# A change to a kernel

A Trainium2 kernel in raw Bass. Each change is traced through the code before it is run; then its result is given, and at the end why.

## The inputs

The reference program's inputs, by name, type and shape:

~~~text
x: float32 [8, 512, 512]
itok_B_0_15: int32 [8]
itok_B_34_63: int32 [8]
fside_Bx16xSxS_0: float32 [8, 16, 512, 512]
itok_B_0_7: int32 [8]
condB_dt: float32 [8]
mask_Bx1xSxS_bk0: bool [8, 1, 512, 512]
L0_cond_down_W: float32 [128, 512]
L0_cond_down_b: float32 [128]
L0_cond_up_W: float32 [512, 128]
L0_cond_up_b: float32 [512]
L0_cond_expert_W: float32 [16, 128, 128]
L0_cond_expert_b: float32 [16, 128]
L0_cond_domain_emb: float32 [16, 128]
L0_cond_ln_gamma: float32 [512]
L0_cond_ln_beta: float32 [512]
L1_cond_W_ada: float32 [512, 1024]
L1_cond_b_ada: float32 [1024]
L1_cond_Wq: float32 [512, 512]
L1_cond_bq: float32 [512]
L1_cond_Wk: float32 [512, 512]
L1_cond_bk: float32 [512]
L1_cond_Wv: float32 [512, 512]
L1_cond_bv: float32 [512]
L1_cond_Wo: float32 [512, 512]
L1_cond_bo: float32 [512]
L1_cond_W1: float32 [512, 2048]
L1_cond_b1: float32 [2048]
L1_cond_W2: float32 [2048, 512]
L1_cond_b2: float32 [512]
L1_cond_g2: float32 [512]
L1_cond_beta2: float32 [512]
L2_cond_Wi: float32 [8, 512, 2048]
L2_cond_bi: float32 [8, 2048]
L2_cond_Wo: float32 [8, 2048, 512]
L2_cond_bo: float32 [8, 512]
L2_cond_gamma: float32 [8, 512]
L2_cond_beta: float32 [8, 512]
L3_cond_A_grid: float32 [2, 512, 512]
L3_cond_B_grid: float32 [3, 512, 512]
~~~

## The kernel

This version passes the check below. Parts that the changes do not touch are left out, as marked.

~~~python
import math
from contextlib import ExitStack
import numpy as np
import concourse.bass as bass
from concourse import mybir
ALU = mybir.AluOpType
ACT = mybir.ActivationFunctionType
F32 = mybir.dt.float32
F16 = mybir.dt.float16
BF16 = mybir.dt.bfloat16
I32 = mybir.dt.int32
U8 = mybir.dt.uint8
LINKS_A = 18
LINKS_B = 134
P = 128
B, S, D = 8, 512, 512
T = S // P
C = D // P
# ... lines 19 to 22 left out
NF = FF // P
NE2 = 8
WS = 256.0
# ... lines 26 to 30 left out
    def __init__(self, order, unsignalled=(), preceding=None):
        self.uses = [0] * 8
        self.place = {}
        last = {bank: key for key, bank in preceding or order}
        self.first, seen = {}, set()
        for key, bank in order:
# ... lines 37 to 71 left out
def attention_slots(final):
    order, ring = [], 0
# ... lines 74 to 81 left out
        for key in keys:
# ... lines 83 to 88 left out
def weight_pieces(a):
    w1 = [(a["W1"][c * P:(c + 1) * P, half * 1024:(half + 1) * 1024], (c, half)) for half in range(2) for c in range(C)]
    w2 = [(a["W2"][k * P:(k + 2) * P, :].rearrange("(k p) n -> p k n", p=P), k) for k in range(0, NF, 2)]
# ... lines 92 to 103 left out
def attention_order(final):
    order = [(("q", 0), 4), (("k", 0), 5), (("v", 0), 6), (("v", 1), 7)]
# ... lines 106 to 110 left out
def attention_pass(nc, a, ada_rows, x2_dram, sh):
    stage, late, stage_in, cols, cols_in = sh["stage"], sh["late"], sh["stage_in"], sh["cols"], sh["cols_in"]
    x1T, x1T_split, w_hi, w_split, x2_out = sh["hT"], sh["hT_split"], sh["w_hi"], sh["w_split"], sh["x2_out"]
    banks = Banks(attention_order(False), ("ctx",))
    banks_final = Banks(attention_order(True), ("ctx",), attention_order(False))
    with ExitStack() as ctx:
        def sb(name, shape, dt):
            return ctx.enter_context(nc.sbuf_tensor(name, shape, dt))
        def sem(name):
            return ctx.enter_context(nc.semaphore(name))
# ... lines 121 to 124 left out
        ident = sb("ident", [P, P], F32)
# ... lines 126 to 141 left out
        xT = [sb(f"xT_{h}", [P, C, S], F16) for h in ("hi", "lo")]
# ... lines 143 to 180 left out
        psum = sh["psum"]
        full = [sem(f"bank{i}_full") for i in range(8)]
# ... lines 183 to 214 left out
        g_split = sem("g_split")
# ... lines 216 to 237 left out
        carrier = sem("wait_carrier")
# ... lines 239 to 254 left out
        def place(it, key):
            return (banks_final if is_final(it) else banks).place[key]
        def claim(pe, it, key):
            bank, _, last = place(it, key)
            signal, per, k = read_by(last)
            if last[0] == "S":
                k += last[1] * T
            if last[0] == "T":
                k += last[1] * T // 2
            first = (banks_final if is_final(it) else banks).first[key]
            pe.wait_ge(signal, base.get(signal, 0) + it * per + (0 if first else k + 1))
            return psum[bank]
        def arrived(eng, it, key):
            bank, before, _ = place(it, key)
            eng.wait_ge(full[bank], it * banks.uses[bank] + before + 1)
            return psum[bank]
        def full_of(it, key):
            return full[place(it, key)[0]]
# ... lines 273 to 408 left out
                l0_tile(pool, it, ("xT", C - 1))
# ... lines 410 to 454 left out
        def _(pe):
            begin(pe, "tensor")
            pe.wait_ge(ident_set, 3)
            def three(out, w, x, first, last):
                pe.matmul(out, w[0], x[0], start=first, stop=False)
                pe.matmul(out, w[0], x[1], start=False, stop=False)
                return pe.matmul(out, w[1], x[0], start=False, stop=last)
# ... lines 462 to 465 left out
            def l0_products(it, key):
# ... lines 467 to 479 left out
                if name == "expert":
                    pe.wait_ge(expert_ready, q + 1)
                    pe.wait_ge(g_split, q + 1)
# ... lines 483 to 486 left out
                mm.then_inc(first_full if it is None else full_of(it, key), 1)
# ... lines 488 to 518 left out
            def sequence(it):
                def project(key):
# ... lines 521 to 524 left out
                    if key == ("q", 0):
# ... lines 526 to 532 left out
                        mm.then_inc(full_of(it, key), 1)
# ... lines 534 to 541 left out
                    mm.then_inc(full_of(it, key), 1)
                def spread(g):
# ... lines 544 to 547 left out
                    mm.then_inc(full_of(it, ("R", g)), 1)
                def scores(u):
# ... lines 550 to 559 left out
                    for i in range(4):
                        rows = slice(HD * i, HD * i + HD)
                        pe.matmul(psum[i][:, :], q32[rows, g, j * P:(j + 1) * P], k32[rows, g, :],
                                  start=i < 2, stop=True).then_inc(full[i], 1)
                def values(v, kb):
                    g = v // 2
                    if kb == 0:
# ... lines 567 to 569 left out
                        for half in range(2):
                            pe.wait_ge(pT_ready[half], 1 + it * (HT // 2) + 4 * v + 4)
# ... lines 572 to 578 left out
                def turn(u, i):
# ... lines 580 to 584 left out
                    mm.then_inc(full_of(it, ("T", u, i)), 1)
                def out_products(c):
# ... lines 587 to 589 left out
                    for t in range(T):
# ... lines 591 to 594 left out
                        if c == C - 1:
                            mm.then_inc(full_of(it, ("wo", t)), 1)
# ... lines 597 to 624 left out
                if is_final(it):
                    for n in range(AHEAD):
                        for c in range(C):
                            if n == 0:
                                pe.wait_ge(x1T_split, (it + 2) * C)
                                pe.wait_ge(w_split, c + 1)
# ... lines 631 to 637 left out
        def _(act):
            begin(act, "scalar")
            def l0_part(it, key):
                q = before_it(it)
                if key[0] == "xT":
                    bank = l0_tile(act, it, key)
                    act.activation(xT[0][:, key[1], :], bank[:, :], ACT.Copy).then_inc(x_hi, 1)
                if key[0] == "x1T":
                    bank = l0_tile(act, it, key)
                    act.activation(x1T[0][:, key[1], :], bank[:, :], ACT.Copy).then_inc(x1_hi, 1)
# ... lines 648 to 651 left out
                if key[0] == "expert":
                    act.wait_ge(expert_ready, q + 1)
                    act.wait_ge(g_split, q + 1)
# ... lines 655 to 662 left out
            def weight_hi(i):
                hi = WEIGHTS[i][1][0]
                act.wait_ge(raw_in[i], 16)
                act.activation(weight_view(hi), raw_view(i, hi), ACT.Copy, scale=WS).then_inc(weights_hi, 1)
# ... lines 667 to 682 left out
            for i, plus in ((0, 1.0), (1, 0.0)):
                act.wait_ge(ada_full, i + 1)
                act.activation(rows[:, i * D:(i + 1) * D], psum[6 + i][0:B, :], ACT.Identity, bias=plus).then_inc(rows_ready, 1)
# ... lines 686 to 688 left out
            def sequence(it):
                def take(key):
# ... lines 691 to 695 left out
                    elif name == "v":
                        bank = arrived(act, it, key)
                        act.activation(v32[:, m, :], bank[:, :], ACT.Copy, scale=1.0 / WS).then_inc(v32_ready, 1)
                    elif name == "R":
# ... lines 700 to 703 left out
                        act.activation(rinv_T[:, :], bank[:, :], ACT.Copy).then_inc(rinv_T_ready, 1)
# ... lines 705 to 709 left out
                def context_hi(g):
                    act.wait_ge(ctx_ready, 1 + it * G + g + 1)
                    act.activation(xT[0][:, g, :], ctx32[:, :], ACT.Identity, bias=bv[:, g:g + 1]).then_inc(ctx_hi, 1)
                def evacuate(u, i):
                    bank = arrived(act, it, ("T", u, i))
                    act.wait_ge(pv_done, 1 + it * (NQ // 2) + max(0, u // 2 - 1))
                    act.activation(pT[:, (u // 2) % 2, i, :, (u % 2) * P:(u % 2 + 1) * P],
                                   bank[:, :].rearrange("p (t q) -> p t q", t=T), ACT.Copy).then_inc(pT_ready[1], 1)
# ... lines 718 to 743 left out
                if is_final(it):
                    for i in range(C):
                        act.wait_ge(stage_in[i], 16)
                        act.activation(sh["w1"][0][:, i, 0:2 * D], stage[:, i, :], ACT.Copy, scale=WS).then_inc(w_hi, 1)
# ... lines 748 to 754 left out
        def _(dve):
# ... lines 756 to 763 left out
            dve.sem_inc(x2_ready, T)
# ... lines 765 to 788 left out
            def weight_lo(i):
                hi, lo = WEIGHTS[i][1]
                dve.wait_ge(weights_hi, i + 1)
                dve.scalar_tensor_tensor(out=weight_view(lo), in0=raw_view(i, hi), scalar=WS, in1=weight_view(hi),
                                         op0=ALU.mult, op1=ALU.subtract).then_inc(weights_split, 1)
            def l0_part(link, it, part):
# ... lines 795 to 807 left out
                if name == "xT":
                    bank = psum[FIRST_BANK[part] if it is None else place(it, part)[0]]
                    dve.wait_ge(x_hi, q * C + i + 1)
                    dve.tensor_tensor(xT[1][:, i, :], bank[:, :], xT[0][:, i, :], ALU.subtract).then_inc(xT_split, 1)
                if name in ("g", "e"):
                    dve.wait_ge(hid_ready, q * 2 + (1 if name == "g" else 2))
                    link(dve.tensor_copy(hT[0], hid32[:, :]))
                    dve.tensor_tensor(hT[1], hid32[:, :], hT[0], ALU.subtract)\
                        .then_inc(g_split if name == "g" else e_split, 1)
                if name == "y":
                    bank = l0_tile(dve, it, ("up", i))
# ... lines 819 to 821 left out
                if name in ("stats0", "stats1"):
# ... lines 823 to 827 left out
                    dve.sem_inc(carrier, 1)
                    dve.bn_aggr(mv[:, i, :], stats[:, i, :]).then_inc(stats_ready, 1)
                if name == "x1T":
                    bank = psum[FIRST_BANK[part] if it is None else place(it, part)[0]]
                    dve.wait_ge(x1_hi, q * C + i + 1)
                    dve.tensor_tensor(x1T[1][:, i, :], bank[:, :], x1T[0][:, i, :], ALU.subtract).then_inc(x1T_split, 1)
# ... lines 834 to 844 left out
            def stats_first(ready):
# ... lines 846 to 850 left out
                dve.sem_inc(carrier, 1)
                for t in range(T):
                    dve.bn_aggr(mv[:, t, :], stats[:, t, :]).then_inc(stats_ready, 1)
            def rstd_first(which):
                dve.wait_ge(stats_ready, which * T + T)
                dve.sem_inc(carrier, 1)
                link(dve.tensor_scalar(var[:, :], mv[:, :, 1], 1e-5, None, ALU.add))
                rsqrt_steps(dve, link, var[:, :], rstd[:, :], newt[:, :], rstd[:, :].bitcast(I32), var[:, :].bitcast(I32))
                dve.sem_inc(rstd_ready, 1)
            def norm_first(which, tiles):
                times, plus = ((ln_g[:, :], ln_b[:, :]), (ada[:, 0, :], ada[:, 1, :]))[which]
                for t in tiles:
                    links[0] += 1
                    dve.scalar_tensor_tensor(out=xin[:, t, :], in0=xin[:, t, :], scalar=mv[:, t, 0:1], in1=times,
                                             op0=ALU.subtract, op1=ALU.mult).then_inc(chain, 1)
                    dve.sem_inc((scaled0, scaled1)[which], 1)
# ... lines 867 to 887 left out
            def sequence(it):
# ... lines 889 to 901 left out
                def context(g):
# ... lines 903 to 905 left out
                    dve.tensor_tensor(ctx32[:, :], psum[7][:, :], rinv_T[:, :], ALU.mult).then_inc(ctx_ready, 1)
# ... lines 907 to 915 left out
                for u in range(SLOTS_ALL):
                    if u == 0:
                        dve.wait_ge(x2_out, 1 + it * 64)
                    for i in range(5):
# ... lines 920 to 923 left out
                        if i < 4 and u < NQ:
                            half = n // 2
# ... lines 926 to 928 left out
                            if i == 2:
                                dve.wait_ge(bias_in[half % NB], (it * USES[half % NB] + half // NB + 1) * 16)
                            dve.sem_inc(carrier, 1)
# ... lines 932 to 961 left out
                if is_final(it):
                    for i in range(C):
                        dve.wait_ge(w_hi, i + 1)
                        dve.scalar_tensor_tensor(out=sh["w1"][1][:, i, 0:2 * D], in0=stage[:, i, :], scalar=WS,
                                                 in1=sh["w1"][0][:, i, 0:2 * D], op0=ALU.mult, op1=ALU.subtract).then_inc(w_split, 1)
# ... lines 967 to 975 left out
STEPS = 2 * NF
LAG_DOWN = 2
NW = 6
# ... lines 979 to 982 left out
CHUNK = {k: (4 + 2 * k if k < NW else NF + k - 3) for k in range(NF)}
LAST_POOL = 3 + 14
KEPT = 4
NORM2 = 2 * NF - 9
def ffn_pass(nc, a, x2_dram, out, sh):
    stage, late, stage_in, cols, cols_in = sh["stage"], sh["late"], sh["stage_in"], sh["cols"], sh["cols_in"]
    w1, xT, w_hi, w_split = sh["w1"], sh["hT"], sh["w_hi"], sh["w_split"]
    order, ring = [], 0
    def in_ring(key):
        nonlocal ring
        order.append((key, 4 + ring % 4))
# ... lines 994 to 1007 stand in the diff
            return ctx.enter_context(nc.sbuf_tensor(name, shape, dt))
        def sem(name):
            return ctx.enter_context(nc.semaphore(name))
        w2 = [sb(f"w2_{h}", [P, NF, D], F16) for h in ("hi", "lo")]
        wl = [sb(f"wl_{h}", [P, NW, 2 * D], F16) for h in ("hi", "lo")]
        raw = stage[:, 0:2, :]
        prod = stage[:, 2:4, :].rearrange("p n (h d) -> p (n h) d", h=2)
        tmp, outt = (stage[:, i, :].rearrange("p (h d) -> p h d", h=2) for i in (4, 5))
        x2_first = stage[:, C:C + 2, :].rearrange("p n (h d) -> p (n h) d", h=2)
        ident = sb("ident2", [P, P], F32)
        dmat = sb("dmat", [P, 10, P], F16)
        bi = sb("bi", [P, NF], F32)
        g2, beta2, b2, b1, dt, idx = (cols[n] for n in ("g2", "beta2", "b2", "b1", "dt", "idx"))
# ... lines 1021 to 1026 stand in the diff
        grid = sb("grid", [P, 3, D], F32)
        halo_w = sb("halo_w", [8, P], F16)
        halo = sb("halo", [8, T, D], F16)
        vsp, msp = ([late[:, i + j, :].bitcast(F16).rearrange("p (t d) -> p t d", t=T) for j in range(2)] for i in (4, 6))
        edge = sb("edge", [P, 4], F32)
        last_grid = [w.rearrange("p c f -> p (c f)").bitcast(F32).rearrange("p (h t d) -> p h t d", h=2, t=T)[:, half, :, :]
                     for w in (w1[0][:, :, :], w1[1][:, :, :]) for half in range(2)] + [prod[:, :, :]]
        last_prod = [w[:, :, :].rearrange("p k d -> p (k d)").bitcast(F32) for w in w2]
        last_ghost = sb("last_ghost", [P, 6], F32)
        half_id, minus_half_id, minus_id = (x2[:, 0, i * P:(i + 1) * P] for i in range(3))
# ... lines 1037 to 1039 left out
        rstd = sb("rstd2", [P, T], F32)
        newt = sb("newt2", [P, T], F32)
        psum = sh["psum"]
        full = [sem(f"ffn_bank{i}_full") for i in range(8)]
        idx_clipped = sem("idx_clipped")
# ... lines 1045 to 1051 stand in the diff
        chunk_hi = sem("chunk_hi")
        chunk_split = sem("chunk_split")
# ... lines 1054 to 1061 stand in the diff
        acc_full = sem("acc_full")
        x3_ready = sem("x3_ready")
        x3b_ready = sem("x3b_ready")
        r_ready = sem("r_ready")
        x2b_ready = sem("x2b_ready")
        h2_ready = sem("h2_ready")
# ... lines 1068 to 1073 left out
        y_done = sem("y_part_done")
# ... lines 1075 to 1089 left out
        carrier = sem("ffn_wait_carrier")
        block = ctx.enter_context(nc.Block())
        BEGUN = {"vector": (sum_ready, chunk_split, y_done, r_ready, g_split),
                 "gpsimd": (beta_prod,), "scalar": (gelu_ready, out_ready, *out_stored)}
        base = {s: 1 for sems in BEGUN.values() for s in sems}
        def begin(eng, name):
            for s in BEGUN[name]:
                eng.sem_inc(s, 1)
        def is_last(it):
            return isinstance(it, int) and it == B - 1
        def is_first(it):
            return isinstance(it, int) and it == 0
# ... lines 1102 to 1108 stand in the diff
                    pe.wait_ge(signal, base[signal] + (it - 1) * per + k + 1)
                elif not is_first(it):
                    pe.wait_ge(signal, base[signal] + (it - 1) * per)
            elif not is_first(it) or not banks.first[key] or signal in base:
                pe.wait_ge(signal, base.get(signal, 0) + it * per + (0 if banks.first[key] else k + 1))
            return psum[bank]
        def arrived(eng, it, key):
            bank, before, _ = banks.place[key]
            eng.wait_ge(full[bank], it * banks.uses[bank] + before + 1)
            return psum[bank]
        def full_of(key):
            return full[banks.place[key][0]]
        def downs(n):
            return n + 1 - n // NF
        PIECES, PIECE_OF_ROW = [], {}
        for i, (src, at) in enumerate(weight_pieces(a)):
            if isinstance(at, tuple):
                width = slice(at[1] * 1024, (at[1] + 1) * 1024)
                PIECES.append((src, staged(stage, late, i, at), w1[0][:, at[0], width], w1[1][:, at[0], width]))
# ... lines 1128 to 1148 left out
        def _(sp):
            for i in range(NS, len(PIECES)):
                if i < NS + 2:
                    sp.wait_ge(w_split, i - NS + 3)
                else:
                    sp.wait_ge(x2b_ready, T)
                signal, _ = staged_in(stage_in, i)
                sp.dma_start(PIECES[i][1], PIECES[i][0]).then_inc(signal, 16)
            sp.dma_start(dmat[:, :, :], a["dmat"]).then_inc(dmat_in, 16)
            sp.dma_start(halo_w[:, :], a["halo"]).then_inc(dmat_in, 16)
            sp.wait_ge(idx_clipped, 1)
            def sequence(it):
                e = sp.value_load(idx[0:1, 0:1] if is_first(it) else idx[0:1, bass.ds(it, 1)], min_val=0, max_val=NE2 - 1)
                def load_chunk(k):
                    sp.wait_ge(chunk_split, 1 + it * NF + max(0, k - 1))
                    sp.dma_start(raw[:, k % 2, :], a["W_l2"][e, k]).then_inc(chunk_in[k % 2], 16)
                def load_rows():
                    if not is_first(it):
# ... lines 1167 to 1169 left out
                def load_next_x2():
                    sp.wait_ge(x2b_ready, it * T + T)
                    if is_first(it):
                        sp.wait_ge(w_split, C + 2)
                    nxt = (it + 1) % B
# ... lines 1175 to 1185 stand in the diff
                if not is_first(it):
                    loads += [(ALPHA[t - 1] if t else -1, 1, stencil_load, (sp, it - 1, "alpha", t)) for t in range(T)]
                    loads += [(BETA[t - 1] if t else ALPHA[-1], 1, stencil_load, (sp, it - 1, "beta", t)) for t in range(T)]
# ... lines 1189 to 1199 stand in the diff
        def alpha_products(pool, it, t):
            pool.wait_ge(f_ready, it * T + t + 1)
            pool.wait_ge(alpha_in, (it * T + t + 1) * 48)
            if t:
                pool.wait_ge(alpha_done, it * T + t)
# ... lines 1205 to 1208 left out
        def beta_products(pool, it, t):
            pool.wait_ge(beta_in, (it * T + t + 1) * 32)
            pool.wait_ge(alpha_done, it * T + T)
            pool.wait_ge(y_done, 1 + it * T + t)
# ... lines 1213 to 1215 left out
            pool.tensor_tensor(prod[:, 2, :], prod[:, 1, :], prod[:, 0, :], ALU.subtract).then_inc(beta_prod, 1)
            pool.tensor_tensor(prod[:, 3, :], prod[:, 1, :], prod[:, 0, :], ALU.add).then_inc(beta_prod, 1)
        def move_x2(pool, src, t):
            pool.tensor_tensor(x2[:, t, :], src[:, t, :], b2[:, :], ALU.add).then_inc(x2b_ready, 1)
        @block.gpsimd
        def _(pool):
            begin(pool, "gpsimd")
            pool.memset(ident[:, :], 0.0).then_inc(ident_set, 1)
# ... lines 1224 to 1230 stand in the diff
            for t in range(T):
# ... lines 1232 to 1242 stand in the diff
                for t in range(0 if is_last(it) else T):
                    pool.wait_ge(r_ready, 1 + it * T + t + 1)
                    move_x2(pool, x2n, t)
            sequence(0)
            with pool.Fori(1, B - 1) as it:
# ... lines 1248 to 1250 left out
            for dst, k in ((half_id, 0.5), (minus_half_id, -0.5), (minus_id, -1.0)):
                pool.tensor_scalar(dst, ident[:, :], k, None, ALU.mult).then_inc(last_pool, 1)
# ... lines 1253 to 1262 left out
        def stencil(pe, bank, t, rows_beside, begins=True):
# ... lines 1264 to 1269 left out
            if rows_beside:
                terms.append((halo_w[:, :], halo[:, t, :]))
# ... lines 1272 to 1277 left out
            plain = [v[:, 3 * (D + 2) + i * D:3 * (D + 2) + (i + 1) * D] for i in range(2)]
            return ext, plain
        @block.tensor
        def _(pe):
            def three(out, w, x, first, last):
# ... lines 1283 to 1292 stand in the diff
                    if is_first(it) and n < AHEAD:
                        pe.wait_ge(sh["ups_ahead"], n + 1)
                        pe.sem_inc(full_of(("up", n)), 1)
                        return
                    bank = claim(pe, it, ("up", n))
                    k = n % NF
                    if is_first(it) and n == NF // 2:
                        pe.wait_ge(w_split, HALF_OF_W1)
# ... lines 1301 to 1315 stand in the diff
                        pe.wait_ge(w_split, PIECE_OF_ROW[n] + 1)
                    pe.wait_ge(g_split, 1 + it * STEPS + n + 1)
                    w = [x[:, k, :] for x in w2] if n < NF else [x[:, k % NW, D:2 * D] for x in wl]
                    for t in range(T):
                        if n == 0 and t == 0:
                            pe.wait_ge(r_ready, 1 + it * T)
                        mm = three(psum[t][:, :], [x[:, n % 4, t * P:(t + 1) * P] for x in gT], w, k == 0, k == NF - 1)
                        if k == NF - 1:
# ... lines 1324 to 1336 stand in the diff
                        pe.sem_inc(full_of(("L3", t)), 1)
                        return
                    pe.wait_ge(alpha_done, it * T)
                    pe.wait_ge(halo_in, it * 128)
                    if t == 0:
                        pe.wait_ge(dmat_in, 32)
                    stencil(pe, bank, t, True).then_inc(full_of(("L3", t)), 1)
                for half in range(2):
                    if half:
# ... lines 1346 to 1375 stand in the diff
            sequence(B - 1)
            def last_stencil(t, rows, ends):
                terms = []
                for m, parts in ((0, vsp), (5, msp)):
# ... lines 1380 to 1382 left out
                for i, (w, x) in enumerate(terms):
                    mm = pe.matmul(psum[t][:, :], w, x, start=False, stop=ends and i == len(terms) - 1)
                if ends:
                    mm.then_inc(full[t], 1)
# ... lines 1387 to 1406 left out
        def alpha_hi(act, it, t):
            act.wait_ge(alpha_prod, it * 12 + 3 * t + 3)
            act.activation(msp[0][:, t, :], prod[:, 1, :], ACT.Copy).then_inc(grid_hi, 1)
            act.wait_ge(v_ready, it * T + t + 1)
            act.activation(vsp[0][:, t, :], tmp[:, 0, :], ACT.Copy).then_inc(grid_hi, 1)
        @block.scalar
        def _(act):
            begin(act, "scalar")
            def piece_hi(i):
                _, src, hi, _ = PIECES[i]
                act.wait_ge(*staged_in(stage_in, i))
                act.activation(hi, src, ACT.Copy, scale=WS).then_inc(w_hi, 1)
# ... lines 1419 to 1431 stand in the diff
                    func, vec = (ACT.Gelu_apprx_sigmoid, b1) if n < NF else (ACT.Gelu, bi)
                    act.activation(g32[:, n % 2, :], bank[:, :], func, scale=1.0 / WS,
                                   bias=vec[:, n % NF:n % NF + 1]).then_inc(gelu_ready, 1)
                    if is_first(it):
# ... lines 1436 to 1439 left out
                    for k in range(NF):
                        if CHUNK[k] == n:
                            act.wait_ge(chunk_in[k % 2], (it * (NF // 2) + k // 2 + 1) * 16)
                            if k >= NW:
                                act.wait_ge(down_done, it * (STEPS - 2) + downs(NF + k - NW))
                            act.activation(wl[0][:, k % NW, :], raw[:, k % 2, :], ACT.Copy, scale=WS)\
                                .then_inc(chunk_hi, 1)
                    if n in ALPHA and not is_first(it):
# ... lines 1448 to 1455 stand in the diff
            sequence(B - 1)
            for t in range(T + 2):
                if t < T:
                    act.wait_ge(last_m2_ready, t + 1)
                    act.activation(msp[0][:, t, :], last_views(t)[1][0], ACT.Copy).then_inc(last_m2_hi, 1)
                    act.wait_ge(last_w_ready, t + 1)
                    act.activation(vsp[0][:, t, :], tmp[:, 0, :], ACT.Copy).then_inc(last_w_hi, 1)
# ... lines 1463 to 1467 left out
        def _(dve):
# ... lines 1469 to 1477 left out
            def norm_stats(link, src, tiles):
# ... lines 1479 to 1481 left out
                dve.sem_inc(carrier, 1)
# ... lines 1483 to 1489 left out
            def norm_scale(link, dst, src, gain, plus, tiles, signal):
# ... lines 1491 to 1494 left out
                for t in tiles:
                    dve.scalar_tensor_tensor(out=dst[:, t, :], in0=dst[:, t, :], scalar=rstd[:, t:t + 1], in1=plus,
                                             op0=ALU.mult, op1=ALU.add).then_inc(signal, 1)
# ... lines 1498 to 1504 left out
            def alpha(link, it, t):
# ... lines 1506 to 1520 left out
                dve.tensor_tensor(vsp[1][:, t, :], w, vsp[0][:, t, :], ALU.subtract).then_inc(alpha_done, 1)
            def beta(link, it, t):
# ... lines 1523 to 1539 left out
                dve.tensor_tensor(s[:, D - 1:D], sbb[:, 1:2], sa[:, 1:2], ALU.subtract).then_inc(y_done, 1)
            def total(it, row, t):
                s = tmp[:, 0, :]
                r = it - 1
                dve.wait_ge(y_done, 1 + r * T + t + 1)
                bank = arrived(dve, it, ("L3", t))
# ... lines 1546 to 1552 left out
            dve.wait_ge(cols_in, 16 * len(cols))
            dve.tensor_scalar(idx[:, :], idx[:, :], 0, NE2 - 1, ALU.max, ALU.min).then_inc(idx_clipped, 1)
            def piece_lo(i):
                _, src, hi, lo = PIECES[i]
                dve.wait_ge(w_hi, i + 1)
# ... lines 1558 to 1576 stand in the diff
                    if n >= 4 and (n - 4) % NF != NF - 1:
                        dve.wait_ge(down_done, it * (STEPS - 2) + downs(n - 4))
                    link(dve.tensor_copy(gT[0][:, n % 4, :], g32[:, n % 2, :]))
                    dve.tensor_tensor(gT[1][:, n % 4, :], g32[:, n % 2, :], gT[0][:, n % 4, :], ALU.subtract)\
                        .then_inc(g_split, 1)
                    if is_first(it):
                        for i in PIECE_AT.get(n, ()):
                            piece_lo(i)
                    for k in range(NF):
                        if CHUNK[k] == n:
                            dve.wait_ge(chunk_hi, it * NF + k + 1)
                            dve.scalar_tensor_tensor(out=wl[1][:, k % NW, :], in0=raw[:, k % 2, :], scalar=WS,
                                                     in1=wl[0][:, k % NW, :], op0=ALU.mult, op1=ALU.subtract)\
                                .then_inc(chunk_split, 1)
                    if not is_first(it):
# ... lines 1592 to 1597 left out
                    if is_last(it):
                        continue
                    if n == NORM2:
                        dve.wait_ge(x2_in, it * 16 + 16)
                        norm_stats(link, x2n, range(T))
                    if n == NORM2 + 1:
# ... lines 1604 to 1613 stand in the diff
            def residual(it, t):
                dve.wait_ge(acc_full, it * 2 * T + T + t + 1)
                dve.wait_ge(x3b_ready, it * T + t + 1)
                dve.scalar_tensor_tensor(out=f[:, t, :], in0=psum[t][:, :], scalar=1.0 / WS, in1=x2[:, t, :],
                                         op0=ALU.mult, op1=ALU.add).then_inc(r_ready, 1)
# ... lines 1619 to 1627 left out
            def last_stats(tiles):
                for t in tiles:
                    residual(B - 1, t)
                for t in tiles:
                    dve.wait_ge(r_ready, 1 + (B - 1) * T + t + 1)
                    dve.sem_inc(carrier, 1)
# ... lines 1634 to 1642 left out
            def last_products(t):
# ... lines 1644 to 1673 left out
                dve.scalar_tensor_tensor(out=ghosts[0], in0=ends(pb, 0), scalar=4.0, in1=hb, op0=ALU.mult, op1=ALU.subtract)\
# ... lines 1675 to 1682 left out
                link(dve.tensor_tensor(w, m1[:, 2:D + 2], m1[:, 0:D], ALU.subtract))
                dve.scalar_tensor_tensor(out=w, in0=w, scalar=0.5, in1=m0, op0=ALU.mult, op1=ALU.subtract)\
                    .then_inc(last_w_ready, 1)
                dve.wait_ge(last_m2_hi, t + 1)
                dve.tensor_tensor(msp[1][:, t, :], m2, msp[0][:, t, :], ALU.subtract)
                dve.wait_ge(last_w_hi, t + 1)
                dve.tensor_tensor(vsp[1][:, t, :], w, vsp[0][:, t, :], ALU.subtract).then_inc(last_split, 1)
            for t in range(T + 2):
                if t < T:
                    last_products(t)
                if t == 0:
                    last_stats((2, 3))
                if t >= 2:
                    dve.wait_ge(full[t - 2], B + 1)
                    dve.wait_ge(out_ready, 1 + (B - 1) * T + t - 2)
                    dve.scalar_tensor_tensor(out=tmp[:, 1, :], in0=psum[t - 2][:, :], scalar=dt[:, B - 1:B],
                                             in1=f[:, t - 2, :], op0=ALU.mult, op1=ALU.add).then_inc(step_ready, 1)
def four_layers(nc, a, out):
    ada_rows = nc.dram_tensor("ada_rows", (B, 2 * D), F32).ap()
    x2 = nc.dram_tensor("x2_rows", (B, S, D), F32).ap()
    with ExitStack() as ctx:
        stage = ctx.enter_context(nc.sbuf_tensor("stage", [P, 6, 2 * D], F32))
        late = ctx.enter_context(nc.sbuf_tensor("late", [P, 8, 2 * D], F32))
        shapes = [(n, [P, D], F32) for n in ("g2", "beta2", "b2")] + [("b1", [P, NF], F32), ("dt", [P, B], F32), ("idx", [1, B], I32)]
        cols = {n: ctx.enter_context(nc.sbuf_tensor(n, shape, dtype)) for n, shape, dtype in shapes}
        stage_in = [ctx.enter_context(nc.semaphore(f"stage{i}_in")) for i in range(NS + 1)]
        w1_words = ctx.enter_context(nc.sbuf_tensor("w1_words", [P, 16, D], F32))
        w1 = [w1_words[:, 8 * i:8 * i + 8, :].rearrange("p n d -> p (n d)").bitcast(F16).rearrange("p (c f) -> p c f", c=C)
              for i in range(2)]
        hT = [ctx.enter_context(nc.sbuf_tensor(f"hT_{h}", [P, C, S], F16)) for h in ("hi", "lo")]
        psum = [ctx.enter_context(nc.psum_tensor(f"bank{i}", [P, S], F32)) for i in range(8)]
        sh = {"psum": psum, "stage": stage, "late": late, "cols": cols, "w1_words": w1_words, "w1": w1, "hT": hT, "stage_in": stage_in}
        for n in ("cols_in", "hT_split", "w_hi", "w_split", "x2_out", "ups_ahead"):
            sh[n] = ctx.enter_context(nc.semaphore(n))
        attention_pass(nc, a, ada_rows, x2, sh)
# ... lines 1718 to 1735 left out
def laid_out(inputs):
    w = {n: np.ascontiguousarray(np.asarray(v)) for n, v in inputs.items()}
    col = lambda v: v.reshape(-1, P).T
    half = D // 2
# ... lines 1740 to 1772 left out
~~~

## The check

Each version is built for the chip and then run in the instruction-level simulator with its race detector on. The run must end, and the outputs must be finite and agree with the reference within bounds. A version can fail by a data race, a semaphore race, a deadlock, NaN or inf, wrong values, a read of memory that it has not written, or a refusal by the build. The simulator fills memory that was never written with NaN and refuses most reads of bytes that still belong to an earlier tile.

## Change 1, to the kernel above

~~~diff
--- before.py
+++ after.py
@@ -994,14 +994,12 @@
         ring += 1
     for n in range(STEPS):
         if n == NF:
-            order += [(("x3T", c), c) for c in range(C)]
+            order.append((("x3T", 0), 0))
             in_ring(("L3", 0))
             in_ring(("L3", 1))
         in_ring(("up", n))
         if n in STENCIL:
             in_ring(("L3", STENCIL[n]))
-    for c in range(C):
-        in_ring(("h2T", c))
     banks = Banks(order)
     with ExitStack() as ctx:
         def sb(name, shape, dt):
@@ -1021,6 +1019,8 @@
         l2_rows = sb("l2_rows", [P, 3, D], F32)
         x2n, x2 = (late[:, i:i + 2, :].rearrange("p n (h d) -> p (n h) d", h=2) for i in (0, 2))
         h2 = sb("h2", [P, T, D], F32)
+        x3_halves = h2[:, :, :].rearrange("p t d -> p (t d)").bitcast(F16).rearrange("p (h t d) -> p h t d", h=2, t=T)
+        h2_halves = [stage[:, 2 + i, :].bitcast(F16).rearrange("p (t d) -> p t d", t=T) for i in range(2)]
         f = sb("f", [P, T, D], F32)
         g32 = sb("g32", [P, 2, S], F32)
         gT = [sb(f"g2T_{h}", [P, 4, S], F16) for h in ("hi", "lo")]
@@ -1045,7 +1045,6 @@
         dmat_in = sem("dmat_in")
         halo_in = sem("halo_in")
         ident_set = sem("ffn_ident_set")
-        zeroed = sem("zeroed")
         x2_in = sem("x2_in")
         rows_in = sem("rows_in")
         chunk_in = [sem(f"chunk{i}_in") for i in range(2)]
@@ -1054,8 +1053,8 @@
         alpha_in = sem("alpha_grids_in")
         beta_in = sem("beta_grids_in")
         hi_done = sem("ffn_hi_done")
-        h2T_split = sem("h2T_split")
-        x3T_split = sem("x3T_split")
+        splits_and_zeroed = sem("splits_and_halo_zeroed")
+        transposed_in = [sem("transposed_hi_in"), sem("transposed_lo_in")]
         gelu_ready = sem("gelu_ready")
         g_split = sem("ffn_g_split")
         down_done = sem("down_done")
@@ -1102,7 +1101,7 @@
         def claim(pe, it, key):
             bank, _, last = banks.place[key]
             k = last[1]
-            signal, per = {"h2T": (h2T_split, C), "x3T": (x3T_split, C), "up": (gelu_ready, STEPS),
+            signal, per = {"x3T": (splits_and_zeroed, 2 * T), "up": (gelu_ready, STEPS),
                            "L3": (sum_ready, T)}[last[0]]
             if last[0] == "L3":
                 if not is_first(it) and not banks.first[key]:
@@ -1175,11 +1174,22 @@
                     sp.dma_start(x2n[:, :, :], x2_dram[nxt].rearrange("(t p) d -> p t d", p=P)).then_inc(x2_in, 16)
                 def load_halo():
                     sp.wait_ge(alpha_done, it * T)
-                    sp.wait_ge(zeroed, 1)
                     for k, part in enumerate((*vsp, *msp)):
                         sp.dma_start(halo[k:k + 1, 1:T, :], part[P - 1:P, 0:T - 1, :]).then_inc(halo_in, 16)
                         sp.dma_start(halo[4 + k:5 + k, 0:T - 1, :], part[0:1, 1:T, :]).then_inc(halo_in, 16)
-                loads = [(CHUNK[k - 2] if k >= 2 else -1, 0, load_chunk, (k,)) for k in range(NF)]
+                def transpose_x3():
+                    arrived(sp, it, ("up", NF - 1))
+                    sp.sem_inc(carrier, 1)
+                    for half, t in ((0, 0), (0, 1), (1, 0), (1, 1), (0, 2), (1, 2)):
+                        if half:
+                            sp.wait_ge(splits_and_zeroed, 1 + it * 2 * T + t + 1)
+                        else:
+                            sp.wait_ge(hi_done, it * 2 * T + t + 1)
+                        sp.sem_inc(carrier, 1)
+                        sp.dma_start(xT[half][:, :, t * P:(t + 1) * P], x3_halves[:, half, t, :], transpose=True)\
+                            .then_inc(transposed_in[half], 16)
+                loads = [(NF, -1, transpose_x3, ())]
+                loads += [(CHUNK[k - 2] if k >= 2 else -1, 0, load_chunk, (k,)) for k in range(NF)]
                 loads += [(ALPHA[1], 2, load_rows, ())]
                 if not is_last(it):
                     loads += [(ALPHA[1], 3, load_next_x2, ())]
@@ -1189,11 +1199,19 @@
                     loads += [(ALPHA[-1], 2, load_halo, ())]
                 for _, _, load, args in sorted(loads, key=lambda x: x[:2]):
                     load(*args)
+                if not is_last(it):
+                    sp.wait_ge(splits_and_zeroed, 1 + it * 2 * T + 2 * T)
+                    arrived(sp, it, ("up", STEPS - 1))
+                    sp.sem_inc(carrier, 1)
+                    for half in range(2):
+                        for t in range(T):
+                            sp.dma_start(xT[half][:, :, t * P:(t + 1) * P], h2_halves[half][:, t, :], transpose=True)\
+                                .then_inc(transposed_in[half], 16)
             sequence(0)
             with sp.Fori(1, B - 1) as it:
                 sequence(it)
             sequence(B - 1)
-            sp.wait_ge(x3T_split, B * C)
+            sp.wait_ge(splits_and_zeroed, 1 + (B - 1) * 2 * T + T)
             sp.wait_ge(sum_ready, 1 + (B - 1) * T)
             for g in (3, 1, 2, 4, 0):
                 sp.dma_start(last_grid[g], a["grids"][g].rearrange("(t p) d -> p t d", p=P)).then_inc(last_grid_in[g], 16)
@@ -1224,7 +1242,7 @@
             pool.wait_ge(ident_set, 1)
             pool.affine_select(out=ident[:, :], in_=ident[:, :], compare_op=ALU.not_equal, fill=1.0, base=0,
                                pattern=[[-1, P]], channel_multiplier=1).then_inc(ident_set, 1)
-            pool.memset(halo[:, :, :].rearrange("p t d -> p (t d)").bitcast(F32), 0.0).then_inc(zeroed, 1)
+            pool.memset(halo[:, :, :].rearrange("p t d -> p (t d)").bitcast(F32), 0.0).then_inc(splits_and_zeroed, 1)
             pool.wait_ge(cols_in, 16 * len(cols))
             pool.wait_ge(stage_in[NS], 16)
             pool.wait_ge(w_split, 2 * C)
@@ -1232,11 +1250,14 @@
                 move_x2(pool, x2_first, t)
             def sequence(it):
                 if not is_first(it):
+                    for half_in in transposed_in:
+                        pool.wait_ge(half_in, it * (2 * T - 1) * 16)
                     for t in range(T):
                         alpha_products(pool, it - 1, t)
                     for t in range(T):
                         beta_products(pool, it - 1, t)
-                arrived(pool, it, ("x3T", C - 1))
+                arrived(pool, it, ("x3T", 0))
+                pool.wait_ge(splits_and_zeroed, 1 + it * 2 * T + T)
                 pool.wait_ge(rows_in, it * 32 + 32)
                 for t in range(T):
                     pool.tensor_tensor(x2[:, t, :], x2[:, t, :], l2_rows[:, 0, :], ALU.add).then_inc(x3b_ready, 1)
@@ -1283,10 +1304,6 @@
                 pe.matmul(out, w[0], x[0], start=first, stop=False)
                 pe.matmul(out, w[0], x[1], start=False, stop=False)
                 return pe.matmul(out, w[1], x[0], start=False, stop=last)
-            def h2_transposes(bank, c):
-                for t in range(T):
-                    mm = pe.transpose(bank[:, t * P:(t + 1) * P], h2[:, t, c * P:(c + 1) * P], ident[:, :])
-                return mm
             pe.wait_ge(sh["hT_split"], (B + 1) * C)
             def sequence(it):
                 def up(n):
@@ -1301,15 +1318,27 @@
                     if n >= NF:
                         pe.wait_ge(chunk_split, 1 + it * NF + k + 1)
                     for c in range(C):
-                        if n % NF == 0:
-                            if n:
-                                pe.wait_ge(x3T_split, it * C + c + 1)
-                            elif not is_first(it):
-                                pe.wait_ge(h2T_split, it * C)
                         w = [x[:, c, k * P:(k + 1) * P] for x in w1] if n < NF else \
                             [x[:, k % NW, c * P:(c + 1) * P] for x in wl]
                         mm = three(bank[:, :], w, [x[:, c, :] for x in xT], c == 0, c == C - 1)
                     mm.then_inc(full_of(("up", n)), 1)
+                def first_ups(half):
+                    ws = [[[x[:, n, c * P:(c + 1) * P] for x in wl] if half else [x[:, c, n * P:(n + 1) * P] for x in w1]
+                           for c in range(C)] for n in range(2)]
+                    first = [claim(pe, it, ("up", half * NF + n)) for n in range(2)]
+                    if half:
+                        pe.wait_ge(chunk_split, 1 + it * NF + 2)
+                        pe.wait_ge(splits_and_zeroed, 1 + it * 2 * T + T)
+                    pe.wait_ge(transposed_in[0], (it * (2 * T - 1) + half * (T - 1)) * 16)
+                    for n in range(2):
+                        for c in range(C):
+                            pe.matmul(first[n][:, :], ws[n][c][0], xT[0][:, c, :], start=c == 0, stop=False)
+                            pe.matmul(first[n][:, :], ws[n][c][1], xT[0][:, c, :], start=False, stop=False)
+                    pe.wait_ge(transposed_in[1], (it * (2 * T - 1) + half * (T - 1)) * 16)
+                    for n in range(2):
+                        for c in range(C):
+                            mm = pe.matmul(first[n][:, :], ws[n][c][0], xT[1][:, c, :], start=False, stop=c == C - 1)
+                        mm.then_inc(full_of(("up", half * NF + n)), 1)
                 def down(n):
                     k = n % NF
                     if is_first(it) and n in PIECE_OF_ROW:
@@ -1324,13 +1353,21 @@
                             mm.then_inc(acc_full, 1)
                     if k < NF - 1:
                         mm.then_inc(down_done, 1)
-                def down_tile(t, ks):
+                def down_tile(half, t, ks):
                     for k in ks:
-                        pe.wait_ge(g_split, 1 + it * STEPS + NF + k + 1)
-                        mm = three(psum[t][:, :], [x[:, k % 4, t * P:(t + 1) * P] for x in gT],
-                                   [x[:, k % NW, D:2 * D] for x in wl], False, k == NF - 1)
+                        pe.wait_ge(g_split, 1 + it * STEPS + half * NF + k + 1)
+                        if is_first(it) and half * NF + k in PIECE_OF_ROW:
+                            pe.wait_ge(w_split, PIECE_OF_ROW[half * NF + k] + 1)
+                        w = [x[:, k % NW, D:2 * D] for x in wl] if half else [x[:, k, :] for x in w2]
+                        mm = three(psum[t][:, :], [x[:, k % 4, t * P:(t + 1) * P] for x in gT], w, False, k == NF - 1)
                         if k == NF - 1:
                             mm.then_inc(acc_full, 1)
+                        elif t == T - 1 and not half:
+                            mm.then_inc(down_done, 1)
+                def last_downs(half):
+                    lasts = range(NF - KEPT, NF - 1)
+                    for t, ks in ((0, lasts), (1, lasts), (0, (NF - 1,)), (1, (NF - 1,)), (2, (*lasts, NF - 1)), (3, (*lasts, NF - 1))):
+                        down_tile(half, t, ks)
                 def run_stencil(t):
                     bank = claim(pe, it, ("L3", t))
                     if is_first(it):
@@ -1346,30 +1383,25 @@
                         if is_first(it):
                             pe.wait_ge(ident_set, 2)
                         run_stencil(0)
-                        for t in range(T):
-                            pe.wait_ge(x3_ready, it * T + T)
-                            for c in range(C):
-                                mm = pe.transpose(psum[c][:, t * P:(t + 1) * P], x2[:, t, c * P:(c + 1) * P], ident[:, :])
-                                if t == T - 1:
-                                    mm.then_inc(full_of(("x3T", c)), 1)
+                        pe.wait_ge(x3_ready, it * T + T)
+                        for c in range(C):
+                            mm = pe.transpose(psum[0][:, c * P:(c + 1) * P], x2[:, T - 1, c * P:(c + 1) * P], ident[:, :])
+                        mm.then_inc(full_of(("x3T", 0)), 1)
                         run_stencil(1)
                     for n in range(half * NF, half * NF + NF):
-                        up(n)
-                        if n - LAG_DOWN >= half * NF and not (is_last(it) and n - LAG_DOWN >= STEPS - KEPT):
+                        if n == NF or n == 0 and not is_first(it):
+                            first_ups(half)
+                        if n % NF > 1 or n < NF and is_first(it):
+                            up(n)
+                        if half * NF <= n - LAG_DOWN < half * NF + NF - KEPT:
                             down(n - LAG_DOWN)
                         if n in STENCIL:
                             run_stencil(STENCIL[n])
-                    if half and is_last(it):
-                        lasts = range(NF - KEPT, NF - 1)
-                        for t, ks in ((0, lasts), (1, lasts), (0, (NF - 1,)), (1, (NF - 1,)), (2, (*lasts, NF - 1)), (3, (*lasts, NF - 1))):
-                            down_tile(t, ks)
-                        return
-                    if half:
-                        pe.wait_ge(h2_ready, it * T + T)
-                        for c in range(C):
-                            h2_transposes(claim(pe, it, ("h2T", c)), c).then_inc(full_of(("h2T", c)), 1)
-                    for n in range(half * NF + NF - LAG_DOWN, half * NF + NF):
-                        down(n)
+                    if half == 0 or is_last(it):
+                        last_downs(half)
+                    else:
+                        for n in range(STEPS - KEPT, STEPS):
+                            down(n)
             sequence(0)
             with pe.Fori(1, B - 1) as it:
                 sequence(it)
@@ -1419,13 +1451,14 @@
             act.wait_ge(cols_in, 16 * len(cols))
             def sequence(it):
                 prev = it - 1
-                def copy_hi(key, c):
-                    bank = arrived(act, it, key)
-                    act.activation(xT[0][:, c, :], bank[:, :], ACT.Copy).then_inc(hi_done, 1)
                 for n in range(STEPS):
                     if n == NF:
-                        for c in range(C):
-                            copy_hi(("x3T", c), c)
+                        for t in range(T - 1):
+                            act.wait_ge(x3_ready, it * T + t + 1)
+                            act.activation(x3_halves[:, 0, t, :], x2[:, t, :], ACT.Copy).then_inc(hi_done, 1)
+                        bank = arrived(act, it, ("x3T", 0))
+                        act.activation(xT[0][:, :, (T - 1) * P:], bank[:, :].rearrange("p (c q) -> p c q", c=C), ACT.Copy)\
+                            .then_inc(hi_done, 1)
                         act.wait_ge(rows_in, it * 32 + 32)
                     bank = arrived(act, it, ("up", n))
                     act.wait_ge(g_split, 1 + it * STEPS + max(0, n - 1))
@@ -1448,8 +1481,14 @@
                         alpha_hi(act, prev, ALPHA.index(n))
                     if n in SUM and not is_first(it):
                         relu_store(act, prev, prev, SUM.index(n))
-                for c in range(0 if is_last(it) else C):
-                    copy_hi(("h2T", c), c)
+                    if n in (NORM2 + 3, NORM2 + 4) and not is_last(it):
+                        if n == NORM2 + 3:
+                            act.wait_ge(y_done, 1 + it * T)
+                            if is_first(it):
+                                act.wait_ge(w_split, len(PIECES))
+                        for t in range(2 * (n - NORM2 - 3), 2 * (n - NORM2 - 2)):
+                            act.wait_ge(h2_ready, it * T + t + 1)
+                            act.activation(h2_halves[0][:, t, :], h2[:, t, :], ACT.Copy).then_inc(hi_done, 1)
             sequence(0)
             with act.Fori(1, B - 1) as it:
                 sequence(it)
@@ -1558,19 +1597,28 @@
                 dve.scalar_tensor_tensor(out=lo, in0=src, scalar=WS, in1=hi, op0=ALU.mult, op1=ALU.subtract).then_inc(w_split, 1)
             def sequence(it, link):
                 prev = it - 1
-                def lo_of(key, k, c, signal):
-                    dve.wait_ge(hi_done, it * 2 * C + k + 1)
-                    dve.tensor_tensor(xT[1][:, c, :], psum[banks.place[key][0]][:, :], xT[0][:, c, :], ALU.subtract)\
-                        .then_inc(signal, 1)
+                def x3_of(t):
+                    dve.wait_ge(acc_full, it * 2 * T + t + 1)
+                    dve.wait_ge(x2b_ready, it * T + t + 1)
+                    dve.scalar_tensor_tensor(out=x2[:, t, :], in0=psum[t][:, :], scalar=1.0 / WS,
+                                             in1=x2[:, t, :], op0=ALU.mult, op1=ALU.add).then_inc(x3_ready, 1)
+                def x3_lo(t):
+                    dve.wait_ge(x3_ready, it * T + t + 1)
+                    dve.wait_ge(hi_done, it * 2 * T + t + 1)
+                    dve.tensor_tensor(x3_halves[:, 1, t, :], x2[:, t, :], x3_halves[:, 0, t, :], ALU.subtract)\
+                        .then_inc(splits_and_zeroed, 1)
                 for n in range(STEPS):
                     if n == NF:
-                        for t in range(T):
-                            dve.wait_ge(acc_full, it * 2 * T + t + 1)
-                            dve.wait_ge(x2b_ready, it * T + t + 1)
-                            dve.scalar_tensor_tensor(out=x2[:, t, :], in0=psum[t][:, :], scalar=1.0 / WS,
-                                                     in1=x2[:, t, :], op0=ALU.mult, op1=ALU.add).then_inc(x3_ready, 1)
-                        for c in range(C):
-                            lo_of(("x3T", c), c, c, x3T_split)
+                        x3_of(0)
+                        x3_of(1)
+                        x3_lo(0)
+                        x3_lo(1)
+                        x3_of(2)
+                        x3_lo(2)
+                        x3_of(3)
+                        dve.wait_ge(hi_done, it * 2 * T + T)
+                        dve.tensor_tensor(xT[1][:, :, (T - 1) * P:], psum[0][:, :].rearrange("p (c q) -> p c q", c=C),
+                                          xT[0][:, :, (T - 1) * P:], ALU.subtract).then_inc(splits_and_zeroed, 1)
                     if n in SUM and not is_first(it):
                         total(it, dt[:, bass.ds(prev, 1)], SUM.index(n))
                     dve.wait_ge(gelu_ready, 1 + it * STEPS + n + 1)
@@ -1604,10 +1652,14 @@
                         norm_rstd(link, 1e-5)
                     if n in (NORM2 + 2, NORM2 + 3):
                         norm_scale(link, h2, x2n, g2[:, :], beta2[:, :], range(2 * (n - NORM2 - 2), 2 * (n - NORM2 - 1)), h2_ready)
+                    if n in (NORM2 + 4, NORM2 + 5):
+                        for t in range(2 * (n - NORM2 - 4), 2 * (n - NORM2 - 3)):
+                            dve.wait_ge(hi_done, it * 2 * T + T + t + 1)
+                            dve.wait_ge(h2_ready, it * T + t + 1)
+                            dve.tensor_tensor(h2_halves[1][:, t, :], h2[:, t, :], h2_halves[0][:, t, :], ALU.subtract)\
+                                .then_inc(splits_and_zeroed, 1)
                 if is_last(it):
                     return
-                for c in range(C):
-                    lo_of(("h2T", c), C + c, c, h2T_split)
                 for t in range(T):
                     residual(it, t)
                 dve.wait_ge(r_ready, 1 + it * T + T)
~~~

### Trace

1. Hunks in order.
 - Order list: `("x3T", 0)` alone on bank 0 replaces x3T on banks 0 to 3; the h2T ring entries go.
 - New views: `x3_halves` over `h2`; `h2_halves` over `stage[:, 2:4]`, the bytes of `prod`.
 - `zeroed`, `h2T_split` and `x3T_split` merge into `splits_and_zeroed`; `transposed_in[2]` is new.
 - `claim` table: x3T entry changed, h2T entry removed.
 - SP: `transpose_x3`, the h2 transposes at the end, the final wait.
 - Pool: memset signal, waits on `transposed_in`, wait before the x2 add.
 - PE: `h2_transposes` removed; `first_ups`, `down_tile(half, ...)`, `last_downs`; x3 tile 3 transposed into `psum[0]`.
 - ACT: hi copies of x3 and h2. DVE: `x3_of`, `x3_lo`, direct lo of tile 3, lo of h2.

2. Sizes. `h2` is [P, 4, 512] F32, 8192 bytes per partition, which is 4096 F16 = 2·4·512. `stage[:, 2+i, :]` is 1024 F32 = 2048 F16 = 4·512. Both views fit. The transposes are 2-byte, end in SBUF, cover 128 partitions and are issued from SP (HWDGE), which agrees with the Trainium skill's page on DMA. Only the SP stream transposes in the printed lines, so the two-stream corruption does not arise. How the builder maps [P, 512] onto [P, C, P] is not printed.

3. Counts of the new semaphores.
 - `hi_done`: x3 gives 3 + 1, h2 gives 4, so 8 per trip, matching `it * 2 * T`.
 - `splits_and_zeroed`: 1 from the memset, then 3 + 1 + 4 from DVE. Trip 0 waits 2 to 5, then 9; the last trip ends at 1 + 56 + 4 = 61, and the SP tail waits 61.
 - `transposed_in[h]`: 3 + 4 = 7 DMAs a trip. `first_ups(1)` at it=0 waits 48, at it=3 waits (21+3)·16 = 384; `first_ups(0)` at it=1 waits 112.
 Each transpose wait is for the whole group, and the next group starts only after `arrived(sp, it, ("up", ...))` of a later step. The skill's warning about several DMAs sharing one semaphore therefore does not bite.

4. Can DVE counts stand in for Pool's memset count? DVE's first split follows `dve.wait_ge(x2b_ready, it * T + t + 1)`, met by `move_x2`, behind the memset on Pool's queue. ScalarE, VectorE and GpSimd queues are FIFO, though the skill warns that Pool cores are not mutually fenced. The instruction itself completes only when all eight cores signal, and a core reaches `move_x2` only after its memset share. This closes.

5. xT reuse. SP first does `arrived(sp, it, ("up", NF - 1))`; matmuls complete in order, so reads by ups 0 to 15 are over. ACT writes tile 3 after the x3T transposes, later on PE, and its columns are disjoint from the DMA ones. Closed.

6. `x3_halves` over `h2`. `norm_scale` writes h2 at n=25, 26. DVE has then passed `gelu_ready` for up 16, whose matmuls waited on both transposed groups. Next trip, ACT writes after that trip's `x3_ready`, behind DVE's last h2 read. Closed.

7. `h2_halves` over `prod`. ACT at n=26 waits `y_done >= 1 + it * T`, and in trip 0 `w_split >= len(PIECES)`. Pool refills `prod` only after `it * (2 * T - 1) * 16` on both semaphores. The wait could block if a BETA step came after 26; BETA is left out, so no finding rests on it.

8. PSUM bank 0. PE transposes after `x3_ready >= it * T + T`, so `x3_of(0)` has read the bank. ACT reads, then DVE after `hi_done >= it * 2 * T + T`. Half 1's down(16) comes after `first_ups(1)`, which waits `1 + it * 2 * T + T`. No overlap of engines there.

9. Downs. Half 0 issues down 0 to 11 in the loop, then `last_downs(0)`. `down_done`: 12 + 3 (k = 12, 13, 14 at t=3) = 15; half 1 adds 15, hence 30 = `STEPS - 2`. DVE at n=14, 15 needs down 10, 11, issued at n=12, 13. `acc_full` rises for t = 0, 1, 2, 3 in that order. The chain x3_of, ACT hi, `x3_lo`, PE tile 3, ACT, DVE has no cycle. Whether `first_ups(1)` meets an L3 bank at up 17 depends on STENCIL, left out.

10. Removed items against their waits. The old x3T block gave `mm.then_inc(full_of(("x3T", c)), 1)` for c = 0 to 3: one count a trip on each of `full[0]` to `full[3]`, hence B = 8 each. The new block has one `mm.then_inc(full_of(("x3T", 0)), 1)`, on `full[0]` only. Does any line still expect the old counts? The DVE tail reads
 `dve.wait_ge(full[t - 2], B + 1)`
 for t = 2 to 5, so on `full[0]` to `full[3]`, with threshold 9. No hunk touches it. The matching producer is `mm.then_inc(full[t], 1)` in `last_stencil`, one count per bank when `ends` is true.

11. By hand. Bank 0: 8 + 1 = 9, so t=2 passes. Bank 1: every ring key lies on banks 4 to 7 by `4 + ring % 4`, so x3T counts are 0 and the tail gives 1. At t=3 DVE waits for 9 on `full[1]`. Could an omitted line supply the other 8? In the passing code the 8 from x3T plus 1 from the stencil already equal `B + 1`; an extra producer would have made that wait a loose one. The changed lines add no increment on `full[1]`, `full[2]` or `full[3]`. `acc_full` is a separate semaphore, and `full` is created anew here as `ffn_bank{i}_full`, so attention counts do not help. DVE stops at t=3 for ever, `step_ready` for tile 1 never comes, and the final outputs cannot be finished.

12. Weighing. The stale threshold is reached on every schedule at the end of the kernel. Earlier possible faults (BETA or STENCIL placement, transpose shape handling) rest on lines not printed. Aliases and counts otherwise close. The forecast is a hang in the tail of the last batch: DVE waiting for 9 on `full[1]`, which holds at most 1.

Verdict before the run: it deadlocks (chance of passing: 4 in 100).

### Result

The version deadlocked.

~~~text
DeadlockException: Deadlock detected!
simulate(): machine quiescent with 5 timeline(s) still parked — deadlock:
  The program has branches, so an instruction said to be still to come may never run.
  Core 0: DVE is stuck at I-12495 (EventSemaphore, just before kernel.py:1750): ffn_bank1_full (Sem196) is 1 and must be >= 9. Everything found on this core that adds to it has run; PE I-9822 (Matmult, kernel.py:1416) is the last in program order.
  Core 0: PE is stuck at I-12511 (EventSemaphore, just after kernel.py:1416): barrier_Pool_Activation_PE_DVE_SP_release (Sem97) is 0 and must be >= 1. PL I-12518 (EventSemaphore) would add 4, but comes 1 instruction after I-12517, where PL is stuck.
  Core 0: SP is stuck at I-12515 (EventSemaphore, just after kernel.py:1217): barrier_Pool_Activation_PE_DVE_SP_release (Sem97) is 0 and must be >= 1. PL I-12518 (EventSemaphore) would add 4, but comes 1 instruction after I-12517, where PL is stuck.
  Core 0: PL is stuck at I-12517 (EventSemaphore, just after kernel.py:49): barrier_Pool_Activation_PE_DVE_SP_gather (Sem96) is 2 and must be >= 4. ACT I-12508 (Drain, just after kernel.py:1438) would add 1, but comes 11 instructions after I-10650, where ACT is stuck; 1 more instruction would add to it.
  Core 0: ACT is stuck at I-10650 (EventSemaphore, just before kernel.py:1436): step_ready (Sem236) is 29 and must be >= 30. DVE I-12496 (TensorScalarPtr, kernel.py:1750) would add 1, but comes 1 instruction after I-12495, where DVE is stuck; 2 more instructions would add to it.
~~~

## Trying a fix

Steps 10 and 11 already found it: the message has DVE at `ffn_bank1_full`, which is 1 and must be >= 9, the stale `B + 1`. ACT, short of `step_ready` 30, and the parked barrier waits follow from DVE. The threshold has to become 9 on bank 0 and 1 on banks 1 to 3.

~~~diff
--- before.py
+++ after.py
@@ -1746,5 +1746,5 @@
                     last_stats((2, 3))
                 if t >= 2:
-                    dve.wait_ge(full[t - 2], B + 1)
+                    dve.wait_ge(full[t - 2], B + 1 if t == 2 else 1)
                     dve.wait_ge(out_ready, 1 + (B - 1) * T + t - 2)
                     dve.scalar_tensor_tensor(out=tmp[:, 1, :], in0=psum[t - 2][:, :], scalar=dt[:, B - 1:B],
~~~

Bank 0 still collects eight transposes plus the last stencil, 9. Banks 1 to 3 receive only the last stencil's count, so a wait for 1 still covers its final matmul. The parked DVE, ACT and barrier waits should then clear. The run had already reached the tail, so the batches before it raised no fault. What remains is a tail hazard or wrong values that the deadlock hid, such as in the layout of the transposes. Chance of passing: 87 in 100.

The patched version passed the check.

The pass confirms the per-bank thresholds and, for the simulator, that no second fault lay hidden behind the deadlock; the patched version was not run on a chip. The patch cures the fault and gives up no overlap and no part of the change. The forecast's "eight transposes" is wrong: PE makes four transposes a trip into bank 0, and the last of them carries the increment, so 32 transposes give eight counts.

## Why change 1 failed

A wait for at least a count must not ask for more than its semaphore collects, and it covers the increment it is meant for only if its threshold counts that increment. The tail waits for the last increment of each bank, so there each threshold is that bank's whole count. This is semaphore arithmetic from the code. Before the change the single threshold served all four banks because x3T put one count a trip on each. A chip would be harmed: the debugging page of the Trainium skill names unsatisfiable semaphore waits as a cause of kernel hangs (not run).

The trace in hindsight. Steps 10 and 11 decided it, and they hold: the removed x3T increments were matched against the untouched tail wait. The message settles the question in step 11 about an omitted producer on bank 1. Steps 2, 7 and 9 left the transpose shape mapping, BETA and STENCIL open. The patched version keeps those lines as the change wrote them and passes, so none of them is a fault in the simulator.

To carry over. When a change adds, removes or merges work that increments a semaphore, recount every threshold on that semaphore, for each bank where there is one per bank, including waits in an untouched tail after the loop.
